# A change to a kernel

A Trainium2 kernel in Tile for eight cores. Each change is traced through the code before it is run; then its result is given, and at the end why.

## The inputs

From the reference program:

~~~python
kernel_name = 'mk_cond_seq_d1_seqx_r2_8a3083'
~~~

The reference program's inputs, by name, type and shape, before any split over the cores:

~~~text
x: bfloat16 [2, 2048, 512]
cond_1024: bfloat16 [2, 512]
L0_cond_g1: bfloat16 [512]
L0_cond_g2: bfloat16 [512]
L0_cond_w_qkv: bfloat16 [512, 1536]
L0_cond_b_qkv: bfloat16 [1536]
L0_cond_w_ao: bfloat16 [512, 512]
L0_cond_b_ao: bfloat16 [512]
L0_cond_w_fc: bfloat16 [512, 4096]
L0_cond_b_fc: bfloat16 [4096]
L0_cond_w_fo: bfloat16 [2048, 512]
L0_cond_b_fo: bfloat16 [512]
L0_cond_w_t1: bfloat16 [512, 1024]
L0_cond_b_t1: bfloat16 [1024]
L0_cond_w_t2: bfloat16 [512, 2048]
L0_cond_b_t2: bfloat16 [2048]
~~~

## The kernel

This version passes the check below.

~~~python
import numpy as np
import concourse.bass as bass
from concourse import mybir
from contextlib import ExitStack
F32 = mybir.dt.float32
F32R = mybir.dt.float32r
BF = mybir.dt.bfloat16
AF = mybir.ActivationFunctionType
ALU = mybir.AluOpType
AX = mybir.AxisListType
P = 128
T = 2048
D = 512
HD = 32
EPS = float(np.finfo(np.float32).eps)
SCALE = 1.0 / float(np.sqrt(HD))
PRE = "L0_cond_"
def input_shard_spec():
    return {"x": ("core_a", None, None), "cond_1024": ("core_a", None)}
def _rope_tables():
    inv = 1.0 / 10000.0 ** (np.arange(0, HD, 2, dtype=np.float32) / np.float32(HD))
    ang = inv[:, None].astype(np.float32) * np.arange(T, dtype=np.float32)[None, :]
    cos = np.repeat(np.cos(ang), 2, axis=0)
    sin = np.repeat(np.sin(ang), 2, axis=0)
    sin[0::2] *= -1.0
    tab = np.stack([np.tile(cos, (4, 1)), np.tile(sin, (4, 1))], axis=1)
    return np.ascontiguousarray(tab, np.float32)
def kernel(tc, ins, outs):
    with ExitStack() as es:
        _body(tc, ins, outs, es)
def _body(tc, ins, outs, es):
    nc = tc.nc
    w = {k[len(PRE):]: v for k, v in ins.items() if k.startswith(PRE)}
    x, cond, out = ins["x"], ins["cond_1024"], outs[0]
    tab_d = nc.inline_tensor(_rope_tables(), name="rope_tab")
    eye = np.eye(P, dtype=np.float32)
    cst_d = nc.inline_tensor(np.ascontiguousarray(np.stack([eye, eye[np.arange(P) ^ 1]], axis=1)), name="cst_tab")
    GROUPS = [list(range(8))]
    ET = mybir.EngineType
    s1p = es.enter_context(tc.tile_pool(name="s1p", bufs=3, space=bass.MemoryType.PSUM))
    fp = es.enter_context(tc.tile_pool(name="fp", bufs=1, space=bass.MemoryType.PSUM))
    s2p = es.enter_context(tc.tile_pool(name="s2p", bufs=3, space=bass.MemoryType.PSUM))
    accp = es.enter_context(tc.tile_pool(name="accp", bufs=1, space=bass.MemoryType.PSUM))
    keep = es.enter_context(tc.tile_pool(name="keep", bufs=1))
    def FB(shape=(P, 512), dt=F32, name="ft"):
        return fp.tile(list(shape), dt, tag="F", name=name)
    def S1B(shape=(P, 512), dt=F32, name="s1"):
        return s1p.tile(list(shape), dt, tag="S1", name=name)
    def S2B(shape=(P, 512), dt=F32, name="s2"):
        return s2p.tile(list(shape), dt, tag="S2", name=name)
    rot = [0]
    def R3(shape=(P, 512), dt=F32, name="r3"):
        rot[0] += 1
        return FB(shape, dt, name) if rot[0] % 4 == 0 else S1B(shape, dt, name)
    def R6(shape=(P, 512), dt=F32, name="r6"):
        rot[0] += 1
        return S2B(shape, dt, name) if rot[0] % 2 == 0 else S1B(shape, dt, name)
    ident = keep.tile([P, P], BF, name="ident")
    oneh = keep.tile([P, 4, P], F32R, name="oneh")
    perm = keep.tile([P, P], F32R, name="perm")
    ones = keep.tile([P, P], F32R, name="ones")
    qT = keep.tile([P, T], F32R, name="qT")
    kT = keep.tile([P, T], F32R, name="kT")
    V = keep.tile([P, 16, 4, 33], BF, name="V")
    wfc = keep.tile([P, 4, 4096], BF, name="wfc")
    wao = keep.tile([P, 4, D], BF, name="wao")
    xown = keep.tile([P, 4, D], BF, name="xown")
    bao = keep.tile([P, D], BF, name="bao")
    vrow = keep.tile([P, P], BF, name="vrow")
    vecs = keep.tile([P, 72], F32, name="vecs")
    ab = keep.tile([P, 16], F32, name="ab")
    bfo = keep.tile([P, D], BF, name="bfo")
    mh = keep.tile([P, 4], F32, name="mh")
    atp = es.enter_context(tc.tile_pool(name="atp", bufs=2))
    wk4 = es.enter_context(tc.tile_pool(name="wk4", bufs=4))
    pro_es = ExitStack()
    pro = pro_es.enter_context(tc.tile_pool(name="pro", bufs=1))
    pro2 = pro_es.enter_context(tc.tile_pool(name="pro2", bufs=2))
    man = tc.manual_schedule(engines={ET.PE, ET.Activation, ET.DVE})
    man.__enter__()
    cst = pro.tile([P, 2, P], F32, name="cst")
    xnat = pro.tile([P, 16, D], BF, name="xnat")
    wt1 = pro.tile([P, 4, 1024], BF, tag="wt1", name="wt1")
    wt2 = [pro.tile([P, 4, 1024], BF, tag="wt2", name="wt2a"), None]
    wraw = pro.tile([P, 4, 3, P], BF, name="wraw")
    brow = pro.tile([P, P], BF, name="brow")
    tab = pro.tile([P, 2, T], F32, name="tab")
    def row(ap):
        return ap.rearrange("(a p) -> a p", p=P)
    def xblk(b):
        nc.sync.dma_start(out=xnat[:, 4 * b:4 * b + 4, :], in_=x[0, b * 512:(b + 1) * 512, :].rearrange("(t p) d -> p t d", p=P))
    nc.vector.memset(vrow[:], 0.0)
    nc.vector.memset(brow[:], 0.0)
    xblk(0)
    nc.scalar.dma_start(out=wt1[:, 0:2, :], in_=w["w_t1"][0:256, :].rearrange("(a p) f -> p a f", p=P))
    nc.sync.dma_start(out=cst[:], in_=cst_d[:, :, :])
    nc.sync.dma_start(out=vrow[0:4, :], in_=row(cond[0, :]))
    nc.scalar.dma_start(out=wt1[:, 2:4, :], in_=w["w_t1"][256:512, :].rearrange("(a p) f -> p a f", p=P))
    xblk(1)
    nc.sync.dma_start(out=vrow[4:12, :], in_=row(w["b_t1"][:]))
    nc.gpsimd.dma_start(out=vrow[12:28, :], in_=row(w["b_t2"][:]))
    nc.gpsimd.dma_start(out=vrow[28:32, :], in_=row(w["g1"][:]))
    nc.gpsimd.dma_start(out=vrow[32:36, :], in_=row(w["g2"][:]))
    nc.gpsimd.dma_start(out=vrow[36:68, :], in_=row(w["b_fc"][:]))
    nc.scalar.dma_start(out=wt2[0][:, 0:2, :], in_=w["w_t2"][0:256, 0:1024].rearrange("(a p) f -> p a f", p=P))
    xblk(2)
    nc.scalar.dma_start(out=wt2[0][:, 2:4, :], in_=w["w_t2"][256:512, 0:1024].rearrange("(a p) f -> p a f", p=P))
    xblk(3)
    pid = nc.sync.partition_id()
    hg = pid % 4
    nc.sync.dma_start(out=brow[0:3, :], in_=w["b_qkv"][:].rearrange("(c x) -> c x", c=3)[:, bass.ds(hg * 128, 128)])
    for c in range(3):
        nc.sync.dma_start(out=wraw[:, :, c, :],
                          in_=w["w_qkv"][:, bass.ds(hg * 128 + c * 512, 128)].rearrange("(a p) f -> p a f", p=P))
    for b in range(4):
        nc.sync.dma_start(out=tab[:, :, b * 512:(b + 1) * 512], in_=tab_d[:, :, b * 512:(b + 1) * 512])
    nc.sync.dma_start(out=xown[:], in_=x[0, :, :].rearrange("(c j p) d -> p c j d", j=4, p=P)[:, :, bass.ds(hg, 1), :].rearrange("p c o d -> p c (o d)"))
    nc.sync.dma_start(out=wao[:], in_=w["w_ao"][:, :].rearrange("(a p) f -> p a f", p=P))
    nc.sync.dma_start(out=bao[:], in_=w["b_ao"][:].rearrange("(o f) -> o f", o=1).partition_broadcast(P))
    nc.sync.dma_start(out=bfo[:], in_=w["b_fo"][:].rearrange("(o f) -> o f", o=1).partition_broadcast(P))
    for a in range(4):
        nc.sync.dma_start(out=wfc[:, a, :], in_=w["w_fc"][a * P:(a + 1) * P, :])
    nc.gpsimd.memset(mh[:], -0.5)
    nc.gpsimd.memset(V[:, :, :, 32:33], 1.0)
    mxs = []
    for i in range(2):
        t = keep.tile([P, 4, P], BF, name=f"mx{i}")
        nc.gpsimd.memset(t[:], 0.0)
        mxs.append(t)
    nc.vector.memset(ones[:].bitcast(F32), 1.0)
    nc.gpsimd.memset(oneh[:].bitcast(F32), 0.0)
    for h in range(4):
        nc.gpsimd.memset(oneh[32 * h:32 * h + 1, h, :].bitcast(F32), 1.0)
    nc.vector.tensor_copy(out=ident[:], in_=cst[:, 0, :])
    nc.vector.tensor_copy(out=perm[:], in_=cst[:, 1, :])
    xT = pro.tile([P, 4, T], F32R, name="xT")
    ssq = pro.tile([P, 16], F32, name="ssq")
    rr = pro.tile([P, 16], F32, name="rr")
    rhi = pro.tile([P, 16], BF, name="rhi")
    rlo = pro.tile([P, 16], F32, name="rlo")
    sqj = pro.tile([P, D], BF, name="sqj")
    def xn_stats(b):
        for t in range(4 * b, 4 * b + 4):
            nc.scalar.activation(sqj[:], xnat[:, t, :], AF.Square, scale=1.0 / float(np.sqrt(D)), accum_out=ssq[:, t:t + 1])
        s = slice(4 * b, 4 * b + 4)
        nc.gpsimd.tensor_scalar_add(out=rr[:, s], in0=ssq[:, s], scalar1=EPS)
        nc.gpsimd.tensor_tensor(out=rr[:, s], in0=rr[:, s], in1=mh[:], op=ALU.pow)
    def xn_diag(b):
        s = slice(4 * b, 4 * b + 4)
        nc.vector.tensor_copy(out=rhi[:, s], in_=rr[:, s])
        nc.vector.tensor_tensor(out=rlo[:, s], in0=rr[:, s], in1=rhi[:, s], op=ALU.subtract)
        dg = pro2.tile([P, 4, 2, P], BF, name="dg")
        for t in range(4):
            nc.vector.tensor_scalar_mul(out=dg[:, t, 0, :], in0=ident[:], scalar1=rr[:, 4 * b + t:4 * b + t + 1])
            nc.vector.tensor_scalar_mul(out=dg[:, t, 1, :], in0=ident[:], scalar1=rlo[:, 4 * b + t:4 * b + t + 1])
        return dg
    def xn_mm(b, dg, split):
        for a in range(4):
            pt = R6()
            for t in range(4):
                for i in range(2):
                    nc.tensor.matmul(pt[:, t * P:(t + 1) * P], lhsT=xnat[:, 4 * b + t, a * P:(a + 1) * P], rhs=dg[:, t, i, :],
                                     start=(t == 0 and i == 0), stop=(i == 1), skip_group_check=True)
            dst = xT[:, a, b * 512:(b + 1) * 512]
            if split and a % 2 == 0:
                nc.scalar.activation(dst, pt[:], AF.Copy)
            else:
                nc.vector.tensor_copy(out=dst, in_=pt[:])
    xn_stats(0)
    xn_stats(1)
    dg0 = xn_diag(0)
    vt = FB((P, P), BF, "vt")
    nc.tensor.transpose(vt[:], vrow[:], ident[:])
    nc.vector.tensor_copy(out=vecs[:], in_=vt[:, 0:72])
    condT = pro.tile([P, 4], BF, name="condT")
    nc.vector.tensor_copy(out=condT[:], in_=vecs[:, 0:4])
    xn_mm(0, dg0, 0)
    dg1 = xn_diag(1)
    xn_stats(2)
    t1 = FB((P, 8), F32, "t1")
    for o in range(8):
        for a in range(4):
            nc.tensor.matmul(t1[:, o:o + 1], lhsT=wt1[:, a, o * P:(o + 1) * P], rhs=condT[:, a:a + 1],
                             start=(o == 0 and a == 0), stop=(a == 3), skip_group_check=True)
    u = pro.tile([P, 8], F32, name="u")
    nc.vector.tensor_tensor(out=u[:], in0=t1[:], in1=vecs[:, 4:12], op=ALU.add)
    eg = pro.tile([P, 4], F32, name="eg")
    nc.scalar.activation(eg[:], u[:, 4:8], AF.Exp, scale=-1.0)
    nc.vector.tensor_scalar_add(out=eg[:], in0=eg[:], scalar1=1.0)
    sg = pro.tile([P, 4], F32, name="sg")
    nc.vector.reciprocal(out=sg[:], in_=eg[:])
    hid = pro.tile([P, 4], F32, name="hid")
    nc.vector.tensor_tensor(out=hid[:], in0=u[:, 0:4], in1=u[:, 4:8], op=ALU.mult)
    nc.vector.tensor_tensor(out=hid[:], in0=hid[:], in1=sg[:], op=ALU.mult)
    hl = pro.tile([P, 4, 2], BF, name="hl")
    nc.vector.tensor_copy(out=hl[:, :, 0], in_=hid[:])
    nc.vector.tensor_tensor(out=hl[:, :, 1], in0=hid[:], in1=hl[:, :, 0], op=ALU.subtract)
    xn_mm(1, dg1, 1)
    xn_stats(3)
    dg2 = xn_diag(2)
    tp = pro.tile([P, 16], F32, name="tp")
    def t2_mm(half, t2, os_):
        for o in os_:
            for a in range(4):
                nc.tensor.matmul(t2[:, o, :], lhsT=wt2[half][:, a, o * P:(o + 1) * P], rhs=hl[:, a, :],
                                 start=(o == 0 and a == 0), stop=(a == 3), skip_group_check=True)
    def t2_fin(half, t2):
        t2s = pro.tile([P, 8, 2], F32, name=f"t2s{half}")
        nc.vector.tensor_copy(out=t2s[:], in_=t2[:])
        hsl = slice(8 * half, 8 * half + 8)
        nc.vector.tensor_tensor(out=tp[:, hsl], in0=t2s[:, :, 0], in1=t2s[:, :, 1], op=ALU.add)
        nc.vector.tensor_tensor(out=tp[:, hsl], in0=tp[:, hsl], in1=vecs[:, 12 + 8 * half:20 + 8 * half], op=ALU.add)
        b0 = 8 * half
        nc.vector.scalar_tensor_tensor(out=ab[:, b0:b0 + 4], in0=tp[:, b0 + 4:b0 + 8], scalar=1.0,
                                       in1=vecs[:, 28 + 4 * half:32 + 4 * half], op0=ALU.add, op1=ALU.mult)
        nc.vector.tensor_copy(out=ab[:, b0 + 4:b0 + 8], in_=tp[:, b0:b0 + 4])
    t2 = FB((P, 8, 2), F32, "t2")
    t2_mm(0, t2, range(8))
    t2_fin(0, t2)
    wt2[1] = pro.tile([P, 4, 1024], BF, tag="wt2", name="wt2b")
    nc.sync.dma_start(out=wt2[1][:], in_=w["w_t2"][:, 1024:2048].rearrange("(a p) f -> p a f", p=P))
    xn_mm(2, dg2, 1)
    dg3 = xn_diag(3)
    wsc = pro.tile([P, 4, 3, P], F32R, name="wsc")
    for a in range(4):
        if a % 2 == 0:
            nc.scalar.activation(wsc[:, a, :, :], wraw[:, a, :, :], AF.Copy, scale=ab[:, a:a + 1])
        else:
            nc.vector.tensor_scalar_mul(out=wsc[:, a, :, :], in0=wraw[:, a, :, :], scalar1=ab[:, a:a + 1])
    sh2 = pro.tile([P, 4, 2], F32R, name="sh2")
    nc.vector.tensor_copy(out=sh2[:], in_=ab[:, 4:8].unsqueeze(2).to_broadcast([P, 4, 2]))
    w0 = pro.tile([P, 4, 3, P], F32R, name="w0")
    nc.vector.tensor_copy(out=w0[:], in_=wraw[:])
    bt = FB((P, P), BF, "bt")
    nc.tensor.transpose(bt[:], brow[:], ident[:])
    cqk = pro.tile([P, 3], F32, name="cqk")
    nc.vector.tensor_copy(out=cqk[:], in_=bt[:, 0:3])
    xn_mm(3, dg3, 1)
    cps = FB((P, 3, 2), F32, "cps")
    for c in range(3):
        for a in range(4):
            nc.tensor.matmul(cps[:, c, :], lhsT=w0[:, a, c, :], rhs=sh2[:, a, :], start=(c == 0 and a == 0), stop=(a == 3),
                             skip_group_check=True)
    nc.vector.tensor_tensor(out=cqk[:], in0=cps[:, :, 0], in1=cqk[:], op=ALU.add)
    kqt = []
    def raw_half(ci, b, p, half):
        for a in (2 * half, 2 * half + 1):
            nc.tensor.matmul(p[:], lhsT=wsc[:, a, ci, :], rhs=xT[:, a, b * 512:(b + 1) * 512], start=(a == 0), stop=(a == 3))
    def raw(ci, b, p=None):
        if p is None:
            p = R3(name="raw")
            raw_half(ci, b, p, 0)
        raw_half(ci, b, p, 1)
        if ci == 0 and b:
            if not kqt:
                kqt.append(pro.tile([P, 3, 512], F32R, tag="wt1", name="kqt"))
            ks = kqt[0][:, b - 1, :]
        else:
            ks = pro2.tile([P, 512], F32R, name="ks")
        nc.scalar.activation(ks[:], p[:], AF.Identity, bias=cqk[:, ci:ci + 1])
        return ks
    def rope(ci, b, ks, fast, late=False):
        p = FB(name="rotp") if late else R3(name="rotp")
        nc.tensor.matmul(p[:], lhsT=perm[:], rhs=ks[:], start=True, stop=True)
        bs = slice(b * 512, (b + 1) * 512)
        dst = (qT, kT)[ci][:, bs]
        ta = pro2.tile([P, 512], F32, name="ta")
        tb = pro2.tile([P, 512], F32, name="tb")
        eng = nc.vector if fast else nc.gpsimd
        eng.tensor_tensor(out=ta[:], in0=ks[:].bitcast(F32), in1=tab[:, 0, bs], op=ALU.mult)
        nc.vector.tensor_tensor(out=tb[:], in0=p[:], in1=tab[:, 1, bs], op=ALU.mult)
        eng.tensor_tensor(out=dst, in0=ta[:], in1=tb[:], op=ALU.add)
    def vraw(b):
        p = R3(name="raw")
        for a in range(4):
            nc.tensor.matmul(p[:], lhsT=wsc[:, a, 2, :], rhs=xT[:, a, b * 512:(b + 1) * 512], start=(a == 0), stop=(a == 3))
        vs = pro2.tile([P, 512], BF, name="vs")
        nc.scalar.activation(vs[:], p[:], AF.Identity, bias=cqk[:, 2:3])
        return vs
    def vtr(b, vs):
        p = R3((P, 4, P), BF, name="vtp")
        for t in range(4):
            nc.tensor.transpose(p[:, t, :], vs[:, t * P:(t + 1) * P], ident[:])
        nc.scalar.activation(V[:, 4 * b:4 * b + 4, :, 0:32], p[:].rearrange("p t (h d) -> p t h d", h=4), AF.Copy)
    units = [(c, hp) for c in range(4) for hp in range(2)]
    NU = len(units)
    NS = 16 * NU
    mts = {}
    pms = {}
    def s1_mm(n, hi, ap):
        u, r = divmod(n, 16)
        c, hp = units[u]
        j, kc = divmod(r, 4)
        h = 2 * hp + hi
        col = c * 512 + j * P
        nc.tensor.matmul(ap, lhsT=qT[32 * h:32 * h + 32, col:col + P],
                         rhs=kT[32 * h:32 * h + 32, kc * 512:(kc + 1) * 512], start=True, stop=True, tile_position=(32 * h, 0))
    def s1_red(n, hi, t):
        u, r = divmod(n, 16)
        j, kc = divmod(r, 4)
        if u not in pms:
            pms[u] = wk4.tile([P, 4, 4, 2], F32, name="pm")
        pm = pms[u]
        if hi is None:
            nc.vector.tensor_reduce(out=pm[:, j, kc, :], in_=t[:], axis=AX.X, op=ALU.max)
        else:
            nc.vector.tensor_reduce(out=pm[:, j, kc, hi:hi + 1], in_=t[:], axis=AX.X, op=ALU.max)
    def mx_make(u):
        hp = units[u][1]
        mxv = mxs[hp][:, :, :].rearrange("p j (h d) -> p j h d", d=32)[:, :, 2 * hp:2 * hp + 2, 0]
        nc.vector.tensor_reduce(out=mxv, in_=pms[u][:].rearrange("p j k h -> p j h k"), axis=AX.X, op=ALU.max)
    def mt_make(u):
        hp = units[u][1]
        mt = atp.tile([P, 512], F32R, name="mt")
        tpm = S1B((P, 4, P), BF, "tpm")
        for j in range(4):
            nc.tensor.transpose(tpm[:, j, :], mxs[hp][:, j, :], ident[:])
        nc.vector.tensor_scalar_mul(out=mt[:], in0=tpm[:].rearrange("p a b -> p (a b)"), scalar1=-1.0)
        mts[u] = mt
    def s1_pre(j, kc):
        n = 4 * j + kc
        ts = [R6(), R6()]
        for hi in range(2):
            s1_mm(n, hi, ts[hi][:])
        for hi in range(2):
            s1_red(n, hi, ts[hi])
    kq = raw(0, 0)
    k0 = raw(1, 0)
    rope(0, 0, kq, True)
    k1 = raw(1, 1)
    rope(1, 0, k0, True)
    k2 = raw(1, 2)
    rope(1, 1, k1, False)
    s1_pre(0, 0)
    s1_pre(1, 0)
    k3 = raw(1, 3)
    rope(1, 2, k2, False)
    s1_pre(2, 0)
    s1_pre(3, 0)
    rope(1, 3, k3, False)
    vs = None
    for kc in range(1, 4):
        for j in range(4):
            s1_pre(j, kc)
            if j == 0:
                vs = vraw(kc - 1)
            if j == 2:
                vtr(kc - 1, vs)
    mx_make(0)
    kqs = {1: raw(0, 1), 2: raw(0, 2)}
    mt_make(0)
    vs = vraw(3)
    kqs[3] = raw(0, 3)
    vtr(3, vs)
    now = [0]
    later = []
    pools = {}
    def ffn_steps(c, recv):
        wk = pools["wk"]
        wfo = pools["wfo"]
        def FT(shape=(P, 512), dt=F32, name="ft"):
            if now[0] < NS + 2:
                return FB(shape, dt, name)
            rot[0] += 1
            i = rot[0] % 7
            if i == 6:
                return FB(shape, dt, name)
            return S1B(shape, dt, name) if i % 2 else S2B(shape, dt, name)
        xb = wk.tile([P, D], F32, name="xb")
        nc.gpsimd.tensor_tensor(out=xb[:], in0=xown[:, c, :], in1=bao[:], op=ALU.add)
        loc = wk.tile([P, 4, P], BF, name="loc")
        nc.gpsimd.tensor_copy(out=loc[:], in_=recv[:, bass.ds(goff, 4), :])
        yield now[0] + 7
        pt = FT((P, 4, P), BF, "ptr")
        for a in range(4):
            nc.tensor.transpose(pt[:, a, :], loc[:, a, :], ident[:])
        at = wk.tile([P, 4, P], BF, name="at")
        nc.scalar.activation(at[:], pt[:], AF.Copy)
        yield now[0] + 2
        pp = FT((P, D), F32, "pp")
        for a in range(4):
            heavy[0] = 1
            nc.tensor.matmul(pp[:], lhsT=at[:, a, :], rhs=wao[:, a, :], start=(a == 0), stop=(a == 3))
            if a == 1:
                yield now[0] + 1
        x2 = wk.tile([P, D], F32, name="x2")
        nc.vector.tensor_tensor(out=x2[:], in0=pp[:], in1=xb[:], op=ALU.add)
        junk = wk.tile([P, D], BF, name="junk")
        ss = wk.tile([P, 1], F32, name="ss")
        nc.scalar.activation(junk[:], x2[:], AF.Square, scale=1.0 / float(np.sqrt(D)), accum_out=ss[:])
        rs = wk.tile([P, 1], F32, name="rs")
        nc.gpsimd.tensor_scalar_add(out=ss[:], in0=ss[:], scalar1=EPS)
        nc.gpsimd.tensor_tensor(out=rs[:], in0=ss[:], in1=mh[:, 0:1], op=ALU.pow)
        z = wk.tile([P, D], BF, name="z")
        nc.gpsimd.tensor_scalar_mul(out=z[:], in0=x2[:], scalar1=rs[:])
        x2b = wk.tile([P, D], F32, name="x2b")
        nc.gpsimd.tensor_tensor(out=x2b[:], in0=x2[:], in1=bfo[:], op=ALU.add)
        yield now[0] + 3
        pz = FT((P, 4, P), BF, "pz")
        for a in range(4):
            nc.tensor.transpose(pz[:, a, :], z[:, a * P:(a + 1) * P], ident[:])
        hT = wk.tile([P, 4, P], BF, name="hT")
        for a in range(4):
            nc.scalar.activation(hT[:, a, :], pz[:, a, :], AF.Identity, scale=ab[:, 8 + a:9 + a], bias=ab[:, 12 + a:13 + a])
        yield now[0] + 2
        yT = wk.tile([P, 16, P], BF, name="yT")
        for f in range(8):
            pf = FT((P, 4, P), F32, "pf")
            for gate in range(2):
                heavy[0] = 1
                for i in range(2):
                    col = (1 - gate) * 2048 + (2 * f + i) * P
                    nc.tensor.matmul(pf[:, 2 * gate + i, :], lhsT=vrow[:], rhs=ident[:, 36 + col // P:37 + col // P].to_broadcast([P, P]),
                                     start=(i == 0 and gate == 0), stop=False, skip_group_check=True)
                    for a in range(4):
                        nc.tensor.matmul(pf[:, 2 * gate + i, :], lhsT=wfc[:, a, col:col + P], rhs=hT[:, a, :],
                                         start=False, stop=(a == 3), skip_group_check=True)
                if gate == 0:
                    yield now[0] + 1
            th = wk.tile([P, 2, P], F32, name="th")
            vv = wk.tile([P, 2, P], F32, name="vv")
            yo_ = yT[:, 2 * f:2 * f + 2, :]
            if now[0] >= NS + 2:
                nc.scalar.activation(th[:], pf[:, 0:2, :], AF.Tanh, scale=0.5)
                nc.vector.scalar_tensor_tensor(out=vv[:], in0=th[:], scalar=1.0, in1=pf[:, 0:2, :], op0=ALU.add, op1=ALU.mult)
                nc.vector.scalar_tensor_tensor(out=yo_, in0=vv[:], scalar=0.5, in1=pf[:, 2:4, :], op0=ALU.mult, op1=ALU.mult)
            else:
                gu = wk.tile([P, 4, P], F32, name="gu")
                nc.scalar.activation(gu[:], pf[:], AF.Copy)
                def finish_y(th=th, vv=vv, gu=gu, yo_=yo_):
                    nc.scalar.activation(th[:], gu[:, 0:2, :], AF.Tanh, scale=0.5)
                    nc.gpsimd.tensor_tensor(out=vv[:], in0=gu[:, 0:2, :], in1=gu[:, 2:4, :], op=ALU.mult)
                    nc.gpsimd.tensor_scalar(out=th[:], in0=th[:], scalar1=0.5, scalar2=0.5, op0=ALU.mult, op1=ALU.add)
                    nc.gpsimd.tensor_tensor(out=yo_, in0=vv[:], in1=th[:], op=ALU.mult)
                later.append(finish_y)
            yield now[0] + (1 if f < 7 else 3)
        po = FT((P, D), F32, "po")
        for n in range(16):
            heavy[0] = 1
            nc.tensor.matmul(po[:], lhsT=yT[:, n, :], rhs=wfo[:, n, :], start=(n == 0), stop=(n == 15))
            if n % 3 == 2:
                yield now[0] + 1
        yo = wk.tile([P, D], BF, name="yo")
        nc.vector.tensor_tensor(out=yo[:], in0=po[:], in1=x2b[:], op=ALU.add)
        allo = pools["late"].tile([P, 8, D], BF, name="allo")
        with tc.collective(replica_groups=GROUPS, shared_outs=[allo[:]], sems=1) as cc:
            inc = cc.remote_dma_broadcast_einops(allo[:], yo[:], remote_sem=cc.sems[0], repeat="R p f -> S p R f")
            cc.wait_inc(cc.sems[0], inc, acquire=[allo[:]])
        for b in range(2):
            nc.sync.dma_start(out=out[b, c * 512:(c + 1) * 512, :].rearrange("(j p) d -> p j d", p=P), in_=allo[:, 4 * b:4 * b + 4, :])
    def late_pro():
        t2 = FB((P, 8, 2), F32, "t2")
        for q in range(4):
            t2_mm(1, t2, range(2 * q, 2 * q + 2))
            yield now[0] + 1
        t2_fin(1, t2)
        for b in range(1, 4):
            rope(0, b, kqs[b], False, True)
            yield now[0] + 2
    bg = [[late_pro(), 2]]
    heavy = [0]
    def bg_step():
        heavy[0] = 0
        for e in list(bg):
            if e[1] > now[0]:
                continue
            try:
                e[1] = next(e[0])
            except StopIteration:
                bg.remove(e)
                if "wk" not in pools:
                    pro_es.close()
                    wk = es.enter_context(tc.tile_pool(name="wk", bufs=2, reuse_waits="tile"))
                    late = es.enter_context(tc.tile_pool(name="late", bufs=1, reuse_waits="tile"))
                    wfo = late.tile([P, 16, D], BF, name="wfo")
                    for a in range(4):
                        nc.sync.dma_start(out=wfo[:, 4 * a:4 * a + 4, :],
                                          in_=w["w_fo"][a * 512:(a + 1) * 512, :].rearrange("(c p) f -> p c f", p=P))
                    pools.update(wk=wk, late=late, wfo=wfo)
            return
    gp_pid = nc.gpsimd.partition_id()
    goff = (gp_pid // 4) * 4
    pes = {}
    accs = {}
    sends = {}
    def pv(g):
        u, kt = divmod(g, 16)
        c, hp = units[u]
        if kt == 0:
            accs[u] = accp.tile([P, 8, 33], F32, name="acc")
        acc = accs[u]
        pe = pes.pop(g)
        for hi in range(2):
            for j in range(4):
                nc.tensor.matmul(acc[:, hi * 4 + j, :], lhsT=pe[:, hi, j * P:(j + 1) * P], rhs=V[:, kt, 2 * hp + hi, :],
                                 start=(kt == 0 and hi == 0 and j == 0), stop=(kt == 15), skip_group_check=True)
        if kt < 15:
            return
        if hp == 0:
            sends[c] = atp.tile([P, 8, P], BF, name="send")
        send = sends[c]
        rc = atp.tile([P, 8, 1], F32, name="rc")
        nc.vector.reciprocal(out=rc[:], in_=acc[:, :, 32:33])
        for hi in range(2):
            h = 2 * hp + hi
            nc.vector.tensor_tensor(out=send[:, 0:4, 32 * h:32 * h + 32], in0=acc[:, 4 * hi:4 * hi + 4, 0:32],
                                    in1=rc[:, 4 * hi:4 * hi + 4, :].to_broadcast([P, 4, 32]), op=ALU.mult)
        if hp == 1:
            nc.gpsimd.tensor_copy(out=send[:, 4:8, :], in_=send[:, 0:4, :])
            recv = atp.tile([P, 8, P], BF, name="recv")
            with tc.collective(replica_groups=GROUPS, shared_outs=[recv[:]], sems=1) as cc:
                inc = cc.remote_dma_broadcast_einops(recv[:], send[:], remote_sem=cc.sems[0], rearrange="R P S F -> S P R F")
                cc.wait_inc(cc.sems[0], inc, acquire=[recv[:]])
            bg.append([ffn_steps(c, recv), now[0]])
    sched = {g: [] for g in range(NS)}
    for uu in range(NU):
        if uu + 1 < NU:
            todo = list(range(16 * (uu + 1) + (0 if uu < 2 else 3), 16 * (uu + 2)))
            for i, n in enumerate(todo):
                sched[16 * uu + i * 13 // len(todo)].append(n)
        if uu + 3 < NU:
            for i in range(3):
                sched[16 * uu + 13 + i].append(16 * (uu + 3) + i)
    for g in range(NS):
        now[0] = g
        u, kt = divmod(g, 16)
        c, hp = units[u]
        mt = mts[u]
        ns = sched[g]
        S1T = S1B
        s2 = [S2B(), S2B()]
        pad = heavy[0] == 0 or g < 32 or NS - 16 <= g < NS - 13
        hs = [2 * hp, 2 * hp + 1]
        reds = []
        def s1_go(n, hi):
            t = S1T()
            s1_mm(n, hi, t[:])
            reds.append((n, hi, t))
        for hi, h in enumerate(hs):
            if pad:
                nc.tensor.matmul(s2[hi][:], lhsT=oneh[:, h, :], rhs=mt[:], start=True, stop=False)
            else:
                nc.tensor.matmul(s2[hi][:], lhsT=ones[32 * h:32 * h + 1, :], rhs=mt[32 * h:32 * h + 1, :], start=True, stop=False,
                                 tile_position=(32 * h, 0))
        if ns and not pad:
            s1_go(ns[0], 0)
        for hi, h in enumerate(hs):
            nc.tensor.matmul(s2[hi][:], lhsT=kT[32 * h:32 * h + 32, kt * P:(kt + 1) * P],
                             rhs=qT[32 * h:32 * h + 32, c * 512:(c + 1) * 512], start=False, stop=True, tile_position=(32 * h, 0))
        if ns and pad:
            s1_go(ns[0], 0)
        if ns:
            s1_go(ns[0], 1)
        for n in ns[1:]:
            s1_go(n, 0)
            s1_go(n, 1)
        pe = wk4.tile([P, 2, 512], BF, name="pe")
        for hi in range(2):
            nc.scalar.activation(pe[:, hi, :], s2[hi][:], AF.Exp, scale=SCALE)
        pes[g] = pe
        for fn in later:
            fn()
        later.clear()
        for r in reds:
            s1_red(*r)
        if kt == 12 and u + 1 < NU:
            mx_make(u + 1)
        if g >= 2:
            pv(g - 2)
        if kt == 13 and u + 1 < NU:
            mt_make(u + 1)
        bg_step()
    for g in (NS - 2, NS - 1):
        now[0] = g + 2
        for fn in later:
            fn()
        later.clear()
        pv(g)
        bg_step()
    while bg:
        now[0] += 1
        bg_step()
    man.__exit__(None, None, None)
~~~

## The check

Each version is built for the chip and then run in the instruction-level simulator with its race detector on. The run must end, and the outputs must be finite and agree with the reference within bounds. A version can fail by a data race, a semaphore race, a deadlock, NaN or inf, wrong values, a read of memory that it has not written, or a refusal by the build. The simulator fills memory that was never written with NaN and refuses most reads of bytes that still belong to an earlier tile. Tile gives a tile its slot at its first write; tiles of one tag take their slots in the order in which the code first writes them, while other ready work may be reordered; a deadlock over slots is found when the kernel is built.

## Change 1, to the kernel above

~~~diff
--- before.py
+++ after.py
@@ -406,27 +406,31 @@
         yT = wk.tile([P, 16, P], BF, name="yT")
         for f in range(8):
             pf = FT((P, 4, P), F32, "pf")
+            tail = now[0] >= NS + 2
             for gate in range(2):
                 heavy[0] = 1
                 for i in range(2):
                     col = (1 - gate) * 2048 + (2 * f + i) * P
-                    nc.tensor.matmul(pf[:, 2 * gate + i, :], lhsT=vrow[:], rhs=ident[:, 36 + col // P:37 + col // P].to_broadcast([P, P]),
-                                     start=(i == 0 and gate == 0), stop=False, skip_group_check=True)
+                    if tail:
+                        nc.tensor.matmul(pf[:, 2 * gate + i, :], lhsT=vrow[:], rhs=ident[:, 36 + col // P:37 + col // P].to_broadcast([P, P]),
+                                         start=(i == 0 and gate == 0), stop=False, skip_group_check=True)
                     for a in range(4):
                         nc.tensor.matmul(pf[:, 2 * gate + i, :], lhsT=wfc[:, a, col:col + P], rhs=hT[:, a, :],
-                                         start=False, stop=(a == 3), skip_group_check=True)
+                                         start=(not tail and i == 0 and gate == 0 and a == 0), stop=(a == 3), skip_group_check=True)
                 if gate == 0:
                     yield now[0] + 1
             th = wk.tile([P, 2, P], F32, name="th")
             vv = wk.tile([P, 2, P], F32, name="vv")
             yo_ = yT[:, 2 * f:2 * f + 2, :]
-            if now[0] >= NS + 2:
+            if tail:
                 nc.scalar.activation(th[:], pf[:, 0:2, :], AF.Tanh, scale=0.5)
                 nc.vector.scalar_tensor_tensor(out=vv[:], in0=th[:], scalar=1.0, in1=pf[:, 0:2, :], op0=ALU.add, op1=ALU.mult)
                 nc.vector.scalar_tensor_tensor(out=yo_, in0=vv[:], scalar=0.5, in1=pf[:, 2:4, :], op0=ALU.mult, op1=ALU.mult)
             else:
                 gu = wk.tile([P, 4, P], F32, name="gu")
-                nc.scalar.activation(gu[:], pf[:], AF.Copy)
+                for i in range(4):
+                    col = 36 + 2 * f + (16 if i < 2 else 0) + i % 2
+                    nc.scalar.activation(gu[:, i, :], pf[:, i, :], AF.Identity, bias=vecs[:, col:col + 1])
                 def finish_y(th=th, vv=vv, gu=gu, yo_=yo_):
                     nc.scalar.activation(th[:], gu[:, 0:2, :], AF.Tanh, scale=0.5)
                     nc.gpsimd.tensor_tensor(out=vv[:], in0=gu[:, 0:2, :], in1=gu[:, 2:4, :], op=ALU.mult)
@@ -438,7 +442,7 @@
         for n in range(16):
             heavy[0] = 1
             nc.tensor.matmul(po[:], lhsT=yT[:, n, :], rhs=wfo[:, n, :], start=(n == 0), stop=(n == 15))
-            if n % 3 == 2:
+            if n % 2 == 1 and n < 15:
                 yield now[0] + 1
         yo = wk.tile([P, D], BF, name="yo")
         nc.vector.tensor_tensor(out=yo[:], in0=po[:], in1=x2b[:], op=ALU.add)
@@ -521,39 +525,48 @@
         if uu + 3 < NU:
             for i in range(3):
                 sched[16 * uu + 13 + i].append(16 * (uu + 3) + i)
+    s2t = {}
+    def shift(g, hi, pad):
+        u = g // 16
+        hp = units[u][1]
+        h = 2 * hp + hi
+        t = s2t[g, hi] = S2B()
+        if pad:
+            nc.tensor.matmul(t[:], lhsT=oneh[:, h, :], rhs=mts[u][:], start=True, stop=False)
+        else:
+            nc.tensor.matmul(t[:], lhsT=ones[32 * h:32 * h + 1, :], rhs=mts[u][32 * h:32 * h + 1, :], start=True, stop=False,
+                             tile_position=(32 * h, 0))
+    def smm(g, hi):
+        u, kt = divmod(g, 16)
+        c, hp = units[u]
+        h = 2 * hp + hi
+        nc.tensor.matmul(s2t[g, hi][:], lhsT=kT[32 * h:32 * h + 32, kt * P:(kt + 1) * P],
+                         rhs=qT[32 * h:32 * h + 32, c * 512:(c + 1) * 512], start=False, stop=True, tile_position=(32 * h, 0))
+    shift(0, 0, True)
     for g in range(NS):
         now[0] = g
         u, kt = divmod(g, 16)
         c, hp = units[u]
-        mt = mts[u]
         ns = sched[g]
-        S1T = S1B
-        s2 = [S2B(), S2B()]
         pad = heavy[0] == 0 or g < 32 or NS - 16 <= g < NS - 13
-        hs = [2 * hp, 2 * hp + 1]
         reds = []
         def s1_go(n, hi):
-            t = S1T()
+            t = S1B()
             s1_mm(n, hi, t[:])
             reds.append((n, hi, t))
-        for hi, h in enumerate(hs):
-            if pad:
-                nc.tensor.matmul(s2[hi][:], lhsT=oneh[:, h, :], rhs=mt[:], start=True, stop=False)
-            else:
-                nc.tensor.matmul(s2[hi][:], lhsT=ones[32 * h:32 * h + 1, :], rhs=mt[32 * h:32 * h + 1, :], start=True, stop=False,
-                                 tile_position=(32 * h, 0))
-        if ns and not pad:
+        smm(g, 0)
+        shift(g, 1, False)
+        if ns:
             s1_go(ns[0], 0)
-        for hi, h in enumerate(hs):
-            nc.tensor.matmul(s2[hi][:], lhsT=kT[32 * h:32 * h + 32, kt * P:(kt + 1) * P],
-                             rhs=qT[32 * h:32 * h + 32, c * 512:(c + 1) * 512], start=False, stop=True, tile_position=(32 * h, 0))
-        if ns and pad:
-            s1_go(ns[0], 0)
+        smm(g, 1)
         if ns:
             s1_go(ns[0], 1)
         for n in ns[1:]:
             s1_go(n, 0)
             s1_go(n, 1)
+        if not pad and g + 1 < NS:
+            shift(g + 1, 0, False)
+        s2 = [s2t.pop((g, 0)), s2t.pop((g, 1))]
         pe = wk4.tile([P, 2, 512], BF, name="pe")
         for hi in range(2):
             nc.scalar.activation(pe[:, hi, :], s2[hi][:], AF.Exp, scale=SCALE)
@@ -570,6 +583,8 @@
         if kt == 13 and u + 1 < NU:
             mt_make(u + 1)
         bg_step()
+        if pad and g + 1 < NS:
+            shift(g + 1, 0, True)
     for g in (NS - 2, NS - 1):
         now[0] = g + 2
         for fn in later:
~~~

### Trace

1. Hunks in order.
 - `pf` block: `tail` is read once per `f`. Outside the tail the `vrow` bias matmuls go, the start flag moves to `a == 0`, and four Identity activations read `vecs[:, col:col + 1]` into `gu`.
 - `po` loop: `n % 3 == 2` becomes `n % 2 == 1 and n < 15`, which changes the yields and so the background timetable.
 - New `shift`/`smm` around `s2t`: tag S2 (3 PSUM slots), `mts`, `oneh`, `ones`.
 - Main loop: the shift matmul for (g+1, 0) is issued one trip ahead, before the exps when `pad` is false and after `bg_step()` when it is true.

2. Bias columns: does each `pf` plane meet its own bias? The removed matmul took `vrow` row `36 + col // P`, with `col = (1 - gate) * 2048 + (2 * f + i) * P`. Gate 0 gives 36+16+2f+i into planes 0 and 1; gate 1 gives 36+2f+i into planes 2 and 3. The new `36 + 2 * f + (16 if i < 2 else 0) + i % 2` gives the same rows. For f=7 the largest is 67, inside 72. `vecs` is the transpose of `vrow`, copied in the prologue. A [P,1] fp32 SBUF bias, a PSUM input and an SBUF output are legal on ScalarE. The columns match.

3. Start flags: with `tail` false, one start matmul (gate 0, i 0, a 0) covers 128 columns of the bank on all partitions. The Trainium skill's PSUM page says such a matmul clears the written bits of the whole bank on the quadrants written, so a=1..3 accumulate, and planes 1, 2 and 3 overwrite first and then add. With `tail` true the bias matmul still starts, and every other start is False. `tail` is fixed where `pf` is allocated, so the two gates cannot disagree even across a yield. The sums are right.

4. S2 slots: can three slots hold the new lookahead? First writes go (0,0) before the loop, (0,1) in g=0, then (1,0), (1,1), and so on. At g=0 (0,0) and (0,1) are live, and (1,0) takes the third slot. (1,1) takes the slot of (0,0), which exp(0,0) frees, and that exp precedes it in the code. At g=60, (61,0) takes the slot of (59,1), freed by exp in trip 59. At g=127 `g + 1 < NS` stops the shift. `FT` takes S2 only when `now[0] >= NS + 2`, after the loop. The new S2 waits point only to earlier work.

5. `mts` at the unit edge: at g=15 `shift(16, 0, ...)` reads `mts[1]`, made at kt=13. At g=111 it reads `mts[7]`, made at g=109. Tag "mt" has two slots: `mts[2]` at g=29 needs `mts[0]` finished, whose last reader is `shift(15, 1, False)`. The non-pad form reads row 32h, which the transposed max fills. The row tiles of `shift` and `smm` for one head agree; different heads write different banks. This order stands.

6. S1 with two entries in `ns`: four tiles pass through three slots before `s1_red`. The fourth matmul waits on a DVE reduce of the first, which needs no later PE work. The new PE instruction, `shift(g+1,0)`, comes after the exps in these trips, since `pad` is true for g < 32, and its slot is already freed by trip g-1. No cycle comes from it.

7. Timetable of the background generators. `bg_step` runs one eligible entry, oldest first, then returns. Generator 0 is appended at now=33 (g-2=31). Its segments run at 33, 40 (`ptr`), 42 and 43 (`pp`), 46 (`pz`), then f gate 0 at 48+2f and gate 1 at 49+2f, so f=7 at 62/63, and `po` starts at 66.
 - Before the change `po` used 66..71. Generator 1 (appended at 65, first step at 65, due at 72) went straight on at 72.
 - Now yields follow n=1,3,...,13, so `po` uses 66..73. At 72 and 73 generator 0 is first in `bg`, and generator 1 makes `ptr` at 74, two trips late.

8. Does this lateness put two users on the single F slot? Generator 1's `ptr` at 74 follows `yo`'s read of `po` at 73. The older entry wins whenever it is due, and inside `po` every yield is `now[0] + 1`, so `ptr` waits for the end of `po`. F is never crossed.

9. The lateness grows, so generator 2 is followed. Generator 1: `ptr` 74, `pp` 76/77, `pz` 80, f=0 at 82/83, f=7 at 96/97, `po` 100..107. Generator 2 is appended at 97, where generator 1 takes the trip; its first step is at 98, due at 105. Generator 1 holds 105, 106 and 107; generator 2 makes `ptr` at 108, `pp` 110/111, `pz` 114, f=0 at 116/117, f=5 at 126/127, f=6 at 128/129, f=7 at 130/131.

10. Who runs the deferred `finish_y`? With `tail` false the gated product is only put in `later.append(finish_y)`; `yT[:, 2f:2f+2, :]` is written inside it. `later` is emptied in each g trip and in the two trips `now[0] = g + 2` (128 and 129), before `bg_step()`. The end is `while bg: now[0] += 1; bg_step()`, which never touches `later`.
 - f=5 ends at 127; its function runs at the start of now=128.
 - f=6: gate 0 at 128 gives `tail` = (128 >= 130) = False. Gate 1 ends in the `bg_step()` of now=129, the last of the two trips. Its function is appended after that trip's flush, and nothing calls it again.
 - f=7: gate 0 at 130 gives `tail` True and writes `yT` directly.

11. Does the earlier timetable have this hole? There generator 1 ran `ptr` at 72, f=7 at 94/95 and `po` 98..103; generator 2 stepped at 97 and made `ptr` at 104, f=7 at 126/127. Its last function was appended at 127 and flushed at 128. The hole comes with the new yield count.

12. Consequence: for c=2, `yT[:, 12:14, :]` has no writer. `po` starts at 134, and n=12 and 13 are read at 140 through `lhsT=yT[:, n, :]`. Tag `yT` sits in `wk` with bufs=2, so the third tile takes the slot of generator 0's `yT`. Those bytes were never written by this tile and still belong to the earlier one; the read is refused.

13. Generator 3: it is appended at 129, first runs at 132 and is due at 139; generator 2 holds until 141, and the rest is at 142 or later with `tail` True throughout. It loses nothing.

14. Weighing: biases, start flags, S2 lookahead and shift operands hold. The lost `finish_y` for c=2, f=6 follows from fixed Python trip counts, so it occurs on every schedule and core. The first symptom should be a read of unwritten or stale tile bytes by the `po` matmul at n=12; NaN or wrong values would come only if that read were let through.

Verdict before the run: it reads memory that it has not written, or goes out of bounds (chance of passing: 4 in 100).

### Result

The version read memory that it had not written, or went out of bounds.

~~~text
concourse.bass_interp.WorkerFailure: Worker process crashed during simulation: 1 (exit code 1), 2 (exit code 1), 3 (exit code 1), 4 (exit code 1), 5 (exit code 1), 6 (exit code 1), 8 (exit code 1)
Worker 1 raised RuntimeError: Attempt to read data for sbuf tensor yT_4253 (id: 313) accessed memory that's potentially conflicting with
- yT_2103 (line 406, id: 155)
(The other workers' errors are in this exception's `raised`, and on stderr.)
~~~

## Trying a fix

Steps 10 and 12 found this fault: yT_4253, likely the c=2 tile, takes the slot of yT_2103, likely c=0, and its planes 12 and 13 lack their finish_y. A repair must flush later inside `while bg:`; restoring `n % 3 == 2` would merely hide the hole.

~~~diff
--- before.py
+++ after.py
@@ -595,4 +595,7 @@
     while bg:
         now[0] += 1
+        for fn in later:
+            fn()
+        later.clear()
         bg_step()
     man.__exit__(None, None, None)
~~~

The function queued at 129 now runs at 130, before that trip's bg_step and four trips before po starts at 134, so all sixteen planes have writers. Its th and vv are first written before those of f=7, and gu is already full. No tile or byte is added. What remains is a second fault behind the first, in the S2 lookahead or the bias activations, both of which recount cleanly. Chance of passing: 92 in 100.

The patched version passed the check.

The pass confirms that flushing `later` in the drain loop closes the fault; the S2 lookahead and bias activations ran with it, but no run tested them alone, and the patched version was not run on a chip. The patch cures the fault and gives up no part of the change. "A repair must flush later inside `while bg:`" is too strong: a flush in `ffn_steps` just before the first `po` matmul would also serve.

## Why change 1 failed

The deciding rule is from the code: a deferred write exists only if something calls it. The passing kernel also had a `while bg:` that never emptied `later`; there its last `finish_y` was appended at 127, and the flush at 128 ran it. By the code, a chip would multiply stale values into the c=2 output (not run).

The trace in hindsight. The forecast was right. Step 10 decided it, with step 9 supplying the trips and step 12 the unwritten planes; the recount agrees with all three.

One sentence in step 5 is too wide: "The row tiles of `shift` and `smm` for one head agree". That is so only without `pad`; with it, `oneh[:, h, :]` covers all 128 rows and no `tile_position` is given.

The message confirms the `yT` conflict in step 12, but names no trip or plane. The pass of the patched version agrees with the trace's finding that the S2 lookahead holds, without testing it alone.

To carry over. When a change alters how often a background generator yields, recompute its trips up to the end of the loop and check that every deferred write it appends is still flushed before its reader, in the drain loop too.
